# A change to a kernel

A Trainium2 kernel in raw Bass. Each change is traced through the code before it is run; then its result is given, and at the end why.

## The inputs

The reference program's inputs, by name, type and shape:

~~~text
L0_attn_hidden_states: float32 [2, 1024, 256]
L0_attn_Wq: float32 [2048, 256]
L0_attn_Wk: float32 [512, 256]
L0_attn_Wv: float32 [512, 256]
L0_attn_Wo: float32 [256, 2048]
L0_ffn_gate_w: float32 [64, 256]
L0_ffn_w_gate_up: float32 [64, 352, 256]
L0_ffn_w_down: float32 [64, 256, 176]
L0_ffn_ws_gate_up: float32 [704, 256]
L0_ffn_ws_down: float32 [256, 352]
~~~

## The kernel

This version passes the check below. Parts that the changes do not touch are left out, as marked.

~~~python
from contextlib import ExitStack
import numpy as np
import concourse.bass as bass
from concourse import mybir
F32 = mybir.dt.float32
F32R = mybir.dt.float32r
BF16 = mybir.dt.bfloat16
I32 = mybir.dt.int32
U32 = mybir.dt.uint32
ALU = mybir.AluOpType
ACT = mybir.ActivationFunctionType
AX = mybir.AxisListType
P = 128
B, S, H = 2, 1024, 256
# ... lines 15 to 19 left out
TILES = T // P
BT = S // P
WCOLS = (GROUP + 2) * HD
EPS_LN = 1e-5
E, TOPK, FFN = 64, 6, 176
SHARED = 2
WAYS = TOPK
# ... lines 27 to 33 left out
MAX_BLOCKS = T * TOPK // BLK + E - 1
# ... lines 35 to 39 left out
GT = 4
GROUPS = TILES // GT
EARLY = BT
LATE = TILES - EARLY
NORMED = EARLY + 4
# ... lines 45 to 63 left out
Q_COLS, KV_COLS = slice(0, GROUP * HD), slice(GROUP * HD, WCOLS)
# ... lines 65 to 67 left out
SPLIT_W = [-16, 16]
SPLIT_WO = [2, 34]
TURNED_V_ROUNDS = ROUNDS
EXCHANGED_ROUNDS = 3
EARLY_DVE = {(1, 55): [(0, "stats", 0), (0, "stats", 1)], (1, 57): [(0, "stats", 2)], (1, 58): [(0, "stats", 3)],
             (1, 59): [(0, "moments", 0), (0, "moments", 1)], (1, 61): [(0, "inverse", 0)], (1, 62): [(0, "norm", 0)],
             (1, 63): [(0, "norm", 1), (0, "norm", 2)], (2, 3): [(0, "norm", 3)], (2, 7): [(1, "stats", 0)],
             (2, 11): [(1, "stats", 1)], (2, 15): [(1, "stats", 2)], (2, 18): [(1, "stats", 3)],
             (2, 19): [(1, "moments", 0), (1, "moments", 1)], (2, 21): [(0, "top", 0)], (2, 22): [(0, "top", 1)],
# ... lines 77 to 102 stand in the diff
                                               + [2 * STEPS + 55 + 2 * f for f in range(SENDS // 2 - 2)]
                                               + [3 * STEPS + 41 + 2 * f for f in range(GT)]
                                               + [3 * STEPS + 48 + f for f in range(SENDS // 2 - GT)])}
def early_at(schedule, k, n):
    for way_in in ((k, n), (k - 1, n + STEPS), (k + 1, n - STEPS)):
        if way_in in schedule:
            return schedule[way_in]
    return None
def fill_of(f):
# ... lines 112 to 115 left out
def early_bank(k, n):
    for kind, uses in (("turn", EARLY_TURN), ("logits", EARLY_LOGITS), ("place", EARLY_PLACE)):
        if early_at(uses, k, n) is not None and not (kind != "place" and beside_scores(n)):
            return kind, early_at(uses, k, n)
# ... lines 120 to 129 left out
def score_cols(n):
    at_col, spans = score_spans(n)
    return slice(at_col, at_col + spans[-1][1])
# ... lines 133 to 143 left out
def fill_at(n, first):
    if first and n in (STEPS + FILLS["T"][0], STEPS + FILLS["K"][0]):
        return ("K" if n == STEPS + FILLS["T"][0] else "T"), len(FILLS["K"])
    for kind, positions in FILLS.items():
        if at(positions, n) is not None:
# ... lines 149 to 152 left out
def runs(i, per, first, last):
    return i is not None and not (first and i < per) and not (last and i >= per)
# ... lines 155 to 163 left out
def attention(nc, dram, resid, consts):
    with ExitStack() as ctx:
        def sb(name, shape, dt=F32):
            return ctx.enter_context(nc.sbuf_tensor(name, shape, dt))
        def sem(name):
            return ctx.enter_context(nc.semaphore(name))
# ... lines 170 to 182 left out
        pt_hi, pt_lo = pair_of("pt_hi", [P, BT, 2 * P], F32R), pair_of("pt_lo", [P, BT, 2 * P], F32R)
        cos, sin = sb("cos", [P, S]), sb("sin", [P, S])
        probs = sb("probs", [P, 2, S])
        v_turning = sb("v_turning", [P, HALF])
        rows = sb("early_rows", [P, RING_ROWS, ROW])
        neg_max, row_sum, row_inv = sb("neg_max", [P, 4]), sb("row_sum", [P, 16]), sb("row_inv", [P, 16])
        empty = sb("empty", [P, ROW])
        ident_bf, causal = sb("ident_bf", [P, P], BF16), sb("causal", [P, P], BF16)
# ... lines 191 to 208 stand in the diff
        proj_ps = ctx.enter_context(nc.psum_tensor("proj_ps", [P, 512], F32))
        tables_in, resid_in = sem("tables_in"), sem("resid_in")
        x_in, w_in, wo_in, empty_out = sem("x_in"), sem("w_in"), sem("wo_in"), [sem(f"empty_out{g}") for g in range(GROUPS)]
        consts_made, const_step = sem("consts_made"), sem("const_step")
        x_hi_made, x_split = sem("x_hi_made"), sem("x_split")
        w_hi_made, w_split = sem("w_hi_made"), sem("w_split")
        first_hi_made, first_split = sem("first_hi_made"), sem("first_split")
        wo_hi_made, wo_split = sem("wo_hi_made"), sem("wo_split")
        filled = {kind: sem(f"filled_{kind}") for kind in ("rope", "T", "V", "O")}
        v_taken = sem("v_taken")
        proj_taken, cos_made, sin_made = sem("proj_taken"), sem("cos_made"), sem("sin_made")
        turn_made, turn_hi_made, turn_split = sem("turn_made"), sem("turn_hi_made"), sem("turn_split")
        v_hi_made, v_split, resid_added = sem("v_hi_made"), sem("v_split"), sem("resid_added")
        scored, max_made, exped, inv_made = sem("scored"), sem("max_made"), sem("exped"), sem("inv_made")
        transposed, pt_hi_made, pt_split = sem("transposed"), sem("pt_hi_made"), sem("pt_split")
        o_summed, o_hi_made, o_split = sem("o_summed"), sem("o_hi_made"), sem("o_split")
        early_consts, gate_in = sem("early_consts"), sem("early_gate_in")
        stats_made, moments_made, variance_made = sem("early_stats_made"), sem("early_moments_made"), sem("early_variance_made")
        deviation_made, inv_dev_made, normed = sem("early_deviation_made"), sem("early_inv_dev_made"), sem("early_normed")
        turned_x, xt_made, logits_made, logits_taken = sem("early_turned"), sem("early_xt_made"), sem("early_logits_made"), sem("early_logits_taken")
# ... lines 229 to 235 stand in the diff
            return len(FILLS[kind])
        def w_cols(kind, i):
            head = {"K": GROUP, "V": GROUP + 1, "T": GROUP + 1}.get(kind, i % GROUP)
            return slice(head * HD, (head + 1) * HD)
        def half(kind, i):
            return i // GROUP % 2 if kind == "Q" else i % 2
        def kv_of(kind, i):
            return i // (2 * GROUP) % 2 if kind == "Q" else i // 2 % 2
# ... lines 244 to 247 left out
        def turned_into(kind, i):
            if kind == "K":
                cols = slice(half(kind, i) * HALF, (half(kind, i) + 1) * HALF)
# ... lines 251 to 257 left out
        def lower_parts(eng, ops, k, n, first, last):
            i = x_part(k, n, first, last)
            if i is not None:
                cols = slice(i % 2 * HALF, (i % 2 + 1) * HALF)
# ... lines 262 to 284 left out
        def _(sp):
            def body(k, first, last):
                def kv_at(i):
                    return (k + i // SPLITS) % (NKV // KV_ROUND) * KV_ROUND + i % SPLITS
                for step in range(FIRST, FIRST + STEPS):
                    n = step + LOAD_AHEAD
                    i = x_part(k, n, first, last)
                    if i is not None:
# ... lines 293 to 307 left out
                    if first and step == FIRST + STEPS - 1:
                        sp.dma_start(resid[:], dram["x"].rearrange("(i p) c -> p i c", p=P)).then_inc(resid_in, 16)
# ... lines 310 to 318 left out
                    if not first and step % EMPTY_EVERY == 0:
                        c = (k * STEPS + step) // EMPTY_EVERY + -FIRST // EMPTY_EVERY
                        sp.wait_ge(scored, now(k, STEPS, step - 8))
                        sp.dma_start(dram["empty"][c], empty[0:AREAS, :].unsqueeze(1).broadcast_to([AREAS, EMPTY_ROWS, ROW])).then_inc(empty_out[c * GROUPS // EMPTY_DMAS], 16)
# ... lines 323 to 329 left out
        def _(pool):
# ... lines 331 to 353 left out
            pool.iota(expert_ids[:], [[1, E]], base=0, channel_multiplier=0,
# ... lines 355 to 360 left out
            pool.iota(goes_with[:, :, :, 0], [[P * WAYS, EARLY], [1, WAYS]], base=0, channel_multiplier=WAYS,
                      allow_small_or_imprecise_dtypes=True).then_inc(early_consts, 1)
            pool.wait_ge(early_consts, 7)
            pool.wait_ge(tables_in, 32)
            def send(f):
                g, t, way = fill_of(f)
                pool.wait_ge(rows_filled, f + 1)
                pool.wait_ge(slots_made, g * TOPK + way + 1)
                pool.wait_ge(empty_out[g], 16 * EMPTY_DMAS // GROUPS)
                pool.indirect_dma_start(
                    out=dram["rows"], out_offset=bass.IndirectOffsetOnAxis(ap=slots_int[:, t, way:way + 1], axis=0),
# ... lines 372 to 377 stand in the diff
                    if use and use[0] in "KQ" and runs(use[1], per(use[0]), first, last):
                        if not (first and n < STEPS):
                            turn_low(pool, nc.gpsimd, k, *use)
                        made["split"] += 1
                    use = fill_at(n - 1, first)
                    if use and use[0] in "KQ" and runs(use[1], per(use[0]), first, last):
                        r = rope_of(*use)
                        pos = slice(half(*use) * HALF, (half(*use) + 1) * HALF)
                        pool.wait_ge(proj_taken, now(k, len(ROPES), r + 1))
                        if exchanged(k, *use):
# ... lines 388 to 396 left out
                            nc.gpsimd.tensor_tensor(turned[r % 2][0:64], taken[r % 2][64:128], cos[64:128, pos], ALU.mult).then_inc(cos_made, 1)
                            pool.wait_ge(cos_made, 2 * now(k, len(ROPES), r) + 1)
                            nc.gpsimd.tensor_tensor(turned[r % 2][64:128], taken[r % 2][0:64], cos[0:64, pos], ALU.mult).then_inc(cos_made, 1)
                            pool.wait_ge(cos_made, 2 * now(k, len(ROPES), r + 1))
                        else:
                            pool.wait_ge(turn_split, now(k, len(ROPES), r - 1))
                            nc.gpsimd.tensor_tensor(turned[r % 2][:], taken[r % 2][:], cos[:, pos], ALU.mult).then_inc(cos_made, 2)
                            pool.wait_ge(cos_made, 2 * now(k, len(ROPES), r + 1))
                        made["turn"] += 1
                        pool.wait_ge(sin_made, now(k, len(ROPES), r + 1))
                        nc.gpsimd.tensor_tensor(turned[r % 2][:], turned[r % 2][:], turn_sin[r % 2][:],
                                                ALU.add).then_inc(turn_made, 1)
                    if not first:
                        lower_parts(pool, nc.gpsimd, k, n, first, last)
                        made["x"] += x_part(k, n, first, last) is not None
                        for name, positions in (("w", SPLIT_W), ("wo", SPLIT_WO)):
# ... lines 413 to 418 stand in the diff
        @block.scalar
        def _(act):
            act.sem_inc(x_hi_made, SPLITS)
            act.sem_inc(w_hi_made, SPLITS)
            act.sem_inc(wo_hi_made, SPLITS)
            act.sem_inc(proj_taken, len(ROPES))
            act.sem_inc(turn_hi_made, len(ROPES))
            act.sem_inc(v_hi_made, per("V"))
            act.sem_inc(v_taken, per("T"))
# ... lines 428 to 430 left out
            def body(k, first, last):
                for n in range(FIRST, FIRST + STEPS):
# ... lines 433 to 481 left out
                    if i is not None:
# ... lines 483 to 499 left out
                    g = early_at(EARLY_DEVIATION, k, n)
                    if g is not None:
                        tiles = slice(GT * g, GT * (g + 1))
                        act.wait_ge(variance_made, g + 1)
                        nc.scalar.activation(deviation[:, tiles], deviation[:, tiles], ACT.Sqrt).then_inc(deviation_made, 1)
                    turn = early_at(EARLY_TURN, k, n - 1)
                    if turn is not None:
# ... lines 507 to 510 left out
                        if g > 0:
                            act.wait_ge(slots_made, TOPK * g)
                        nc.scalar.activation(xt[:, :, 2 * h * P:2 * (h + 1) * P].rearrange("p k (i t) -> p k i t", i=2),
                                             turn_bank(n - 1).rearrange("p (i k t) -> p k i t", k=HK, i=2), ACT.Copy).then_inc(xt_made, 1)
                    g = early_at(EARLY_LOGITS, k, n - 1)
                    if g is not None:
                        act.wait_ge(logits_made, g + 1)
                        nc.scalar.activation(logits, turn_bank(n - 1)[:, 0:GT * E].rearrange("p (i e) -> p i e", e=E),
                                             ACT.Copy).then_inc(logits_taken, 1)
                    g = early_at(EARLY_EXP, k, n)
                    if g is not None:
                        act.wait_ge(shifted_made, g + 1)
                        nc.scalar.activation(logits, logits, ACT.Exp)
                        nc.scalar.activation(exp_top[:], exp_top[:], ACT.Exp).then_inc(exps_made, 1)
                    if k * STEPS + n in EARLY_FILL:
                        f = EARLY_FILL[k * STEPS + n]
                        g, t, way = fill_of(f)
                        act.wait_ge(weights_made, g + 1)
# ... lines 529 to 531 left out
                        nc.scalar.activation(rows[:, f % RING_ROWS, 0:H], resid[:, t, :], ACT.Copy)
# ... lines 533 to 536 left out
        def _(dve):
# ... lines 538 to 545 left out
            def then(ins):
                steps[0] += 1
                ins.then_inc(early_step, 1)
                dve.wait_ge(early_step, steps[0])
            def route(k, n):
                g = early_at(EARLY_PLACE, k, n - 1)
                if g is not None:
                    dve.wait_ge(placed, g + 1)
                    if g > 0:
                        dve.wait_ge(base_moved, g)
                        dve.wait_ge(slots_made, TOPK * g)
                    dve.tensor_tensor(slot_of, proj_ps[:, 0:GT * E].rearrange("p (i e) -> p i e", e=E),
                                      base[:].unsqueeze(1).broadcast_to([P, GT, E]), ALU.add).then_inc(slot_of_made, 1)
                    dve.wait_ge(slot_of_made, g + 1)
                    dve.tensor_tensor(base[:], proj_ps[:, GT * E:(GT + 1) * E], base[:], ALU.add).then_inc(base_moved, 1)
                for g, part, i in early_at(EARLY_DVE, k, n) or []:
                    route_part(g, part, i)
            def route_part(g, part, i):
# ... lines 564 to 575 stand in the diff
                if part == "inverse":
                    dve.wait_ge(deviation_made, g + 1)
                    dve.reciprocal(inv_dev[:, tiles], deviation[:, tiles]).then_inc(inv_dev_made, 1)
                if part == "norm":
                    t = GT * g + i
                    dve.wait_ge(inv_dev_made, g + 1)
                    dve.tensor_scalar(resid[:, t, :], resid[:, t, :], moments[:, t, 0:1], inv_dev[:, t:t + 1],
                                      ALU.subtract, ALU.mult).then_inc(normed, 1)
                if part == "top":
                    dve.wait_ge(logits_taken, g + 1)
                    for t in (2 * i, 2 * i + 1):
                        dve.max(top[:, t, :], logits[:, t, :]).then_inc(top_made, 1)
                if part == "ids":
                    dve.wait_ge(top_made, GT * (g + 1))
                    for t in (2 * i, 2 * i + 1):
                        dve.max_index(top_at[:, t, :], top[:, t, :], logits[:, t, :]).then_inc(ids_made, 1)
                if part == "mask":
                    if i == 0:
                        dve.wait_ge(ids_made, GT * (g + 1))
# ... lines 595 to 604 stand in the diff
                    dve.tensor_tensor(logits, logits, top[:, :, 0:1].broadcast_to([P, GT, E]), ALU.subtract)
                    dve.tensor_tensor(exp_top[:], top[:, :, 0:TOPK], top[:, :, 0:1].broadcast_to([P, GT, TOPK]),
                                      ALU.subtract).then_inc(shifted_made, 1)
                if part == "weigh" and i == 0:
                    dve.wait_ge(exps_made, g + 1)
                    dve.tensor_reduce(sum_all[:], logits, AX.X, ALU.add)
                    then(dve.tensor_reduce(sum_top[:], exp_top[:], AX.X, ALU.add))
                if part == "weigh" and i == 1:
                    then(dve.scalar_tensor_tensor(out=sum_top[:], in0=sum_all[:], scalar=EPS_TOPK, in1=sum_top[:],
                                                  op0=ALU.mult, op1=ALU.add))
                    then(dve.reciprocal(sum_top[:], sum_top[:]))
# ... lines 616 to 630 stand in the diff
                dve.wait_ge(proj_taken, now(k, len(ROPES), r + 1))
                dve.wait_ge(turn_made, now(k, len(ROPES), r - 1))
                if k < 0:
                    dve.wait_ge(tables_in, 32)
                if exchanged(k, kind, i):
                    nc.vector.tensor_tensor(turn_sin[r % 2][:], taken[r % 2][:], sin[:, pos], ALU.mult).then_inc(sin_made, 1)
                else:
                    nc.vector.tensor_tensor(turn_sin[r % 2][0:64], taken[r % 2][64:128], sin[64:128, pos], ALU.mult)
                    nc.vector.tensor_tensor(turn_sin[r % 2][64:128], taken[r % 2][0:64], sin[0:64, pos],
                                            ALU.mult).then_inc(sin_made, 1)
            def body(k, first, last):
                for n in range(FIRST, FIRST + STEPS):
# ... lines 643 to 646 left out
                    if runs(m, STEPS, first, last):
                        for i, (a, z) in enumerate(chunks(m)):
                            c = chunks_before(m) + i
                            part = (slice(None), slice(a, z), slice(P * (m % 2), P * (m % 2) + P))
                            dve.wait_ge(pt_hi_made, now(k, CHUNKS, c + 1))
                            nc.vector.tensor_tensor(pt_lo[m // 2 % 2][part],
                                                    pt_ps[c % 2][:, 0:P * (z - a)].rearrange("p (k q) -> p k q", q=P),
                                                    pt_hi[m // 2 % 2][part].bitcast(F32), ALU.subtract).then_inc(pt_split, 1)
                    j = (n - 6) // 2
                    if n % 2 == 0 and runs(j, PAIRS, first, last):
                        part = (slice(None), slice(256 * (j % 2), 256 * (j % 2) + 256))
                        dve.wait_ge(o_hi_made, now(k, PAIRS, j + 1))
                        nc.vector.tensor_tensor(o_lo[j // 2 % 2][part], o_ps[:, 0:256], o_hi[j // 2 % 2][part].bitcast(F32),
# ... lines 660 to 664 left out
                    if n % 4 == 1 and runs(q, QUADS, first, last):
                        dve.wait_ge(exped, now(k, STEPS, 4 * q + 4))
                        cols = slice(q % 4 * 4, q % 4 * 4 + 4)
                        nc.vector.reciprocal(row_inv[:, cols], row_sum[:, cols]).then_inc(inv_made, 1)
                    use = fill_at(n - 1, first)
                    if use and use[0] == "O" and runs(use[1], per("O"), first, last):
# ... lines 671 to 673 left out
                        for t in range(2):
                            tile = 4 * (i // 8 % 2) + 2 * (i % 2) + t
                            col = 4 * (i // 2 % 4) + 2 * (i % 2) + t
                            row = resid[:].rearrange("p i c -> p (i c)")[:, bass.ds(k // (NKV // KV_ROUND) * (BT * H) + tile * H, H)]
                            ins = nc.vector.scalar_tensor_tensor(out=row, in0=proj_ps[:, t * H:(t + 1) * H],
                                                                 scalar=row_inv[:, col:col + 1], in1=row,
                                                                 op0=ALU.mult, op1=ALU.add)
# ... lines 681 to 689 left out
                    if runs(n, STEPS, first, last):
                        dve.wait_ge(scored, now(k, STEPS, n + 1))
                        nc.vector.tensor_reduce(neg_max[:, n % 4:n % 4 + 1], scores_ps[n % 2][:, score_cols(n)],
                                                AX.X, ALU.max, negate=True).then_inc(max_made, 1)
# ... lines 694 to 700 left out
        def _(pe):
# ... lines 702 to 714 left out
            def body(k, first, last):
                def bank_free(n):
# ... lines 717 to 729 left out
                    elif use[0] == "logits":
# ... lines 731 to 741 left out
                def fill(n, kind, i):
                    bank_free(n)
                    u = kv_of(kind, i)
                    if kind == "O":
# ... lines 746 to 750 left out
                        for t in range(2):
                            tok = slice((a * 2 + t) * P, (a * 2 + t + 1) * P)
# ... lines 753 to 771 left out
                    if kind == "V":
                        for t in range(4):
                            tok = slice((4 * half(kind, i) + t) * P, (4 * half(kind, i) + t + 1) * P)
# ... lines 775 to 779 left out
                    tok = slice(half(kind, i) * HALF, (half(kind, i) + 1) * HALF)
# ... lines 781 to 784 left out
                for n in range(FIRST, FIRST + STEPS):
                    if runs(n, STEPS, first, last):
# ... lines 787 to 793 left out
                        qt = (slice(None), slice(P * (n % 4), P * (n % 4) + P))
                        at_col, spans = score_spans(n)
                        for c0, c1 in spans:
                            keys = slice(c0, c1)
# ... lines 798 to 816 left out
                    if runs(j, PAIRS, first, last):
# ... lines 818 to 823 left out
                        for t in (range(count // 2) if n % 2 == 0 else range(count // 2, count)):
                            q0 = P if t == count - 1 else 0
                            qs = slice(q0, 2 * P)
# ... lines 827 to 833 left out
                    turn = early_at(EARLY_TURN, k, n)
                    if turn is not None:
# ... lines 836 to 839 left out
                        for t in range(2):
                            for c in range(HK):
                                mm = nc.tensor.transpose(turn_bank(n)[:, (t * HK + c) * P:(t * HK + c + 1) * P],
                                                         resid[:, GT * g + 2 * h + t, c * P:(c + 1) * P], ident[:])
                        mm.then_inc(turned_x, 1)
                    g = early_at(EARLY_LOGITS, k, n)
                    if g is not None:
# ... lines 847 to 855 left out
                    g = early_at(EARLY_PLACE, k, n)
                    if g is not None:
                        bank_free(n)
                        pe.wait_ge(mask_made, g + 1)
                        pe.wait_ge(early_consts, 7)
                        for t in range(GT):
                            out = proj_ps[:, t * E:(t + 1) * E]
                            nc.tensor.matmul(out, before[:], mask[:, t, :], start=True, stop=(t == 0))
                            for u in range(t):
                                nc.tensor.matmul(out, ones[:], mask[:, u, :], start=False, stop=(u == t - 1))
                        for t in range(GT):
                            mm = nc.tensor.matmul(proj_ps[:, GT * E:(GT + 1) * E], ones[:], mask[:, t, :],
# ... lines 868 to 872 left out
def feed_forward(nc, dram, resid, consts, out):
    with ExitStack() as ctx:
        def sb(name, shape, dt=F32):
            return ctx.enter_context(nc.sbuf_tensor(name, shape, dt))
        def sem(name):
            return ctx.enter_context(nc.semaphore(name))
        ident = consts["ident"]
        before, ones, base = consts["before"], consts["ones"], consts["base"]
        expert_ids, gate = consts["expert_ids"], consts["gate"]
# ... lines 882 to 887 left out
        exp_top = sb("exp_top", [P, LATE, TOPK])
        sum_all, sum_top = sb("sum_all", [P, LATE]), sb("sum_top", [P, LATE])
        chosen = sb("chosen", [P, TOPK, LATE, E], BF16)
        mask = sb("mask", [P, 2, LATE, E], BF16)
        area = sb("area", [P, E])
        counts, counts_int = sb("counts", [P, E]), sb("counts_int", [P, E], I32)
        blocks, blocks_to = sb("blocks", [P, E]), sb("blocks_to", [P, E])
        one_row = sb("one_row", [P, E])
        slot_of = sb("slot_of", [P, LATE, E])
        late_product = sb("product", [P, LATE, E])
        slots, slots_int = sb("slots", [P, LATE, TOPK]), sb("slots_int", [P, LATE, TOPK], I32)
# ... lines 899 to 901 left out
        started, owner, owner_int = sb("started", [P, E]), sb("owner", [P, 1]), sb("owner_int", [P, 1], I32)
        passed, owner_start = sb("passed", [P, E]), sb("owner_start", [P, 1])
        row_block, row_block_int = sb("row_block", [P, 1]), sb("row_block_int", [P, 1], I32)
        block_triples, block_triples_int = sb("triples", [P, 1]), sb("triples_int", [P, 1], I32)
# ... lines 906 to 921 left out
        moments_made, late_deviation_made, late_normed = sem("moments_made"), sem("late_deviation_made"), sem("late_normed")
        xt_turned, xt_made, logits_made = sem("xt_turned"), sem("xt_made"), sem("logits_made")
        shifted_made, exps_made = sem("shifted_made"), sem("exps_made")
        mask_made, places_made = sem("mask_made"), sem("places_made")
        slots_made, table_made = sem("slots_made"), sem("table_made")
# ... lines 927 to 939 left out
        def in_space(at_col, middle, width):
            cols = [slice(at_col + i * middle * width, at_col + (i + 1) * middle * width) for i in range(3)]
# ... lines 942 to 945 left out
        y_sb, dest, weight = in_space(6 * 2 * BLK, SUB, H), three("dest", [P, SUB], I32), three("weight", [P, SUB])
# ... lines 947 to 950 left out
        stats, moments = sb("stats2", [P, TILES, 6]), sb("moments2", [P, TILES, 2])
# ... lines 952 to 972 left out
        def triples_of(eng):
            eng.wait_ge(table_in, 16)
            return eng.value_load(table[0:1, 2 * P:2 * P + 1], min_val=T * TOPK // BLK // 3, max_val=(MAX_BLOCKS + 1) // 3)
        def block_of(i, u):
            return 3 * i + u, u % 3, i + u // 3 + 1
        def store(act, g):
            act.wait_ge(normed, closing[g].stop)
            tiles = slice(closing[g].start, closing[g].stop)
            act.dma_start(out_tiles[tiles].rearrange("i p c -> p i c"), resid[:, tiles, :]).then_inc(out_done, 16)
# ... lines 982 to 985 left out
        def late(g):
            return slice(g * GT, (g + 1) * GT)
# ... lines 988 to 990 left out
        def _(sp):
# ... lines 992 to 1016 left out
            sp.wait_ge(sent, 16 * TOPK * LATE)
# ... lines 1018 to 1032 left out
        def _(pool):
# ... lines 1034 to 1046 left out
            pool.iota(late_goes_with[:, :, :, 0], [[P * WAYS, LATE], [1, WAYS]], base=EARLY * P * WAYS, channel_multiplier=WAYS,
# ... lines 1048 to 1052 left out
            for i in (1, 3):
                pool.tensor_copy(rows[:, i, :, 0:H],
                                 resid[:, EARLY + i, :].unsqueeze(1).broadcast_to([P, WAYS, H])).then_inc(rows_filled_pool, 1)
            for g in range(LATE // GT):
                pool.wait_ge(rows_ready, g + 1)
                for j in range(TOPK):
                    pool.wait_ge(slots_made, g * TOPK + j + 1)
                    for i in range(g * GT, (g + 1) * GT):
                        pool.indirect_dma_start(
                            out=dram["rows"], out_offset=bass.IndirectOffsetOnAxis(ap=slots_int[:, i, j:j + 1], axis=0),
# ... lines 1063 to 1092 left out
            pool.wait_ge(sent, 16 * TOPK * LATE)
# ... lines 1094 to 1114 left out
            for t in range(TILES):
                pool.wait_ge(parts_in[t % RING], 16 * (t // RING + 1))
                pool.tensor_tensor(resid[:, t, :], resid[:, t, :], parts[t % RING][:, PE_WAYS, :],
                                   ALU.add).then_inc(pool_summed, 1)
        @block.scalar
        def _(act):
# ... lines 1121 to 1132 left out
            def fill_rows(i):
                act.activation(rows[:, i, :, 0:H], resid[:, EARLY + i, :].unsqueeze(1).broadcast_to([P, WAYS, H]),
# ... lines 1135 to 1146 left out
            act.wait_ge(moments_made, 1)
# ... lines 1148 to 1194 left out
            def weigh(i, u):
# ... lines 1196 to 1211 left out
            with act.Fori(0, triples) as i:
                for u in range(1, 4):
# ... lines 1214 to 1218 left out
                    weigh(i, u - 1)
            hidden_upper(triples, 0)
            weigh(triples, 0)
            for g in range(len(closing)):
                act.wait_ge(variance_made, g + 1)
                tiles = slice(closing[g].start, closing[g].stop)
                nc.scalar.activation(deviation[:, tiles], deviation[:, tiles], ACT.Sqrt).then_inc(deviation_made, 1)
                act.wait_ge(scales_made, g + 1)
                for t in closing[g]:
                    nc.scalar.activation(resid[:, t, :], resid[:, t, :], ACT.Identity, scale=inv_dev[:, t:t + 1],
# ... lines 1229 to 1231 left out
        def _(dve):
# ... lines 1233 to 1239 left out
            def then(ins):
                steps[0] += 1
                ins.then_inc(dve_step, 1)
                dve.wait_ge(dve_step, steps[0])
            dve.sem_inc(shared_hidden_made, 3)
            dve.sem_inc(shared_added, 3)
            def shared_hide(n):
                dve.wait_ge(shared_silu_made, done(n))
                dve.wait_ge(shared_downed, done(n // 2, 2))
                dve.tensor_tensor(shared_hidden[n % 4][:], shared_silu[n % 2][:, 0, :], shared_gate_up_ps[n % 2][:, BLK:2 * BLK], ALU.mult)
                at = n % SHARED * UP_AT
                dve.tensor_tensor(shared_tails[n // 2 % 2][at:at + TAIL], shared_silu[n % 2][0:TAIL, 1, :],
                                  tail_of(n)[UP_AT:UP_AT + TAIL, 0:BLK], ALU.mult).then_inc(shared_hidden_made, 1)
            def shared_add(chunk):
                dve.wait_ge(shared_downed, done(chunk))
                tok = resid[:].rearrange("p i c -> p (i c)")[:, chunk * (2 * H):(chunk + 1) * (2 * H)]
                dve.tensor_tensor(tok, shared_y_ps[chunk % 2], tok, ALU.add).then_inc(shared_added, 1)
            def moments_of(g):
                for i in range(g * GT, (g + 1) * GT):
                    ins = dve.bn_stats(late_stats[:, i, :], resid[:, EARLY + i, :])
                then(ins)
                for i in range(g * GT, (g + 1) * GT):
                    ins = dve.bn_aggr(late_moments[:, i, :], late_stats[:, i, :])
                then(ins)
                dve.tensor_scalar(late_deviation[:, late(g)], late_moments[:, late(g), 1], EPS_LN, None,
                                  ALU.add).then_inc(moments_made, 1)
            def norms(g):
                dve.wait_ge(late_deviation_made, 1)
                then(dve.reciprocal(late_inv_dev[:, late(g)], late_deviation[:, late(g)]))
                for i in range(g * GT, (g + 1) * GT):
                    dve.tensor_scalar(resid[:, EARLY + i, :], resid[:, EARLY + i, :], late_moments[:, i, 0:1], late_inv_dev[:, i:i + 1],
                                      ALU.subtract, ALU.mult).then_inc(late_normed, 1)
            def logits_of(i):
                return logits_ps[i // GT][:, i % GT * E:(i % GT + 1) * E]
            def tops(g):
# ... lines 1275 to 1278 left out
                dve.tensor_tensor(shifted[:, late(g)], logits_ps[g][:, 0:GT * E].rearrange("p (i e) -> p i e", e=E),
                                  top[:, late(g), 0:1].broadcast_to([P, GT, E]), ALU.subtract)
                dve.tensor_tensor(exp_top[:, late(g)], top[:, late(g), 0:TOPK],
                                  top[:, late(g), 0:1].broadcast_to([P, GT, TOPK]), ALU.subtract).then_inc(shifted_made, 1)
# ... lines 1283 to 1288 left out
            def choices(g):
                for j in range(TOPK):
                    ins = dve.tensor_tensor(chosen[:, j, late(g)], expert_ids[:].unsqueeze(1).broadcast_to([P, GT, E]),
                                            top_id[:, late(g), j:j + 1].broadcast_to([P, GT, E]), ALU.is_equal)
                then(ins)
            def masks(g):
                then(dve.tensor_tensor(mask[:, 1, late(g)], chosen[:, 0, late(g)], chosen[:, 1, late(g)], ALU.add))
                for j in range(2, TOPK):
                    ins = dve.tensor_tensor(mask[:, j % 2, late(g)], mask[:, (j - 1) % 2, late(g)], chosen[:, j, late(g)], ALU.add)
                    then(ins)
                dve.sem_inc(mask_made, 1)
            def weights(g):
                dve.wait_ge(exps_made, 2 * (g + 1))
                dve.tensor_reduce(sum_all[:, late(g)], exp_all[:, late(g)], AX.X, ALU.add)
                then(dve.tensor_reduce(sum_top[:, late(g)], exp_top[:, late(g)], AX.X, ALU.add))
                then(dve.scalar_tensor_tensor(out=sum_top[:, late(g)], in0=sum_all[:, late(g)], scalar=EPS_TOPK,
                                              in1=sum_top[:, late(g)], op0=ALU.mult, op1=ALU.add))
                then(dve.reciprocal(sum_top[:, late(g)], sum_top[:, late(g)]))
                then(dve.tensor_tensor(late_goes_with[:, late(g), 0:TOPK, 1], exp_top[:, late(g)],
                                       sum_top[:, late(g)].unsqueeze(2).broadcast_to([P, GT, TOPK]), ALU.mult))
# ... lines 1309 to 1312 left out
            def places(g):
                dve.wait_ge(places_made, g + 1)
                then(dve.tensor_tensor(slot_of[:, late(g)], places_ps[g].rearrange("p (i e) -> p i e", e=E),
                                       base[:].unsqueeze(1).broadcast_to([P, GT, E]), ALU.add))
            def slot(g, j):
                then(dve.tensor_tensor(late_product[:, late(g)], chosen[:, j, late(g)], slot_of[:, late(g)], ALU.mult))
                then(dve.tensor_reduce(slots[:, late(g), j], late_product[:, late(g)], AX.X, ALU.add))
                dve.tensor_copy(slots_int[:, late(g), j], slots[:, late(g), j]).then_inc(slots_made, 1)
            def table_chain():
                then(dve.tensor_tensor(base[:], base[:], area[:], ALU.subtract))
                then(dve.scalar_tensor_tensor(out=counts[:], in0=counts_ps[:, 0:E], scalar=float(BLK - 1), in1=base[:],
                                              op0=ALU.add, op1=ALU.add))
                then(dve.tensor_copy(counts_int[:], counts[:]))
                then(dve.tensor_scalar(counts_int[:], counts_int[:], BLK.bit_length() - 1, None, ALU.logical_shift_right))
                then(dve.tensor_copy(blocks[:], counts_int[:]))
                then(dve.tensor_tensor_scan(blocks_to[:], one_row[:], blocks[:], 0.0, ALU.mult, ALU.add))
                then(dve.tensor_tensor(started[:], blocks_to[:], blocks[:], ALU.subtract))
                then(dve.tensor_scalar(passed[:], started[:], block_id[:], None, ALU.is_le))
                dve.tensor_reduce(owner[:], passed[:], AX.X, ALU.add)
                then(dve.tensor_tensor(started[:], started[:], passed[:], ALU.mult))
                then(dve.tensor_reduce(owner_start[:], started[:], AX.X, ALU.max))
                then(dve.tensor_scalar(owner[:], owner[:], 1.0, None, ALU.subtract))
                dve.tensor_copy(owner_int[:], owner[:])
                then(dve.scalar_tensor_tensor(out=row_block[:], in0=owner[:], scalar=float(CAP // BLK), in1=block_id[:],
                                              op0=ALU.mult, op1=ALU.add))
                then(dve.tensor_tensor(row_block[:], row_block[:], owner_start[:], ALU.subtract))
                then(dve.tensor_copy(row_block_int[:], row_block[:]))
                then(dve.tensor_scalar(block_triples[:], blocks_to[:, E - 1:E], 171.0, 171.0, ALU.mult, ALU.add))
# ... lines 1341 to 1354 left out
            slot(0, 0)
            notes(0)
            slot(0, 1)
            shared_hide(1)
            ids(1)
            slot(0, 2)
# ... lines 1361 to 1363 left out
            slot(0, 3)
            slot(0, 4)
# ... lines 1366 to 1368 left out
            slot(0, 5)
            places(1)
            notes(1)
            slot(1, 0)
            shared_hide(4)
            slot(1, 1)
            shared_hide(5)
            shared_add(1)
            slot(1, 2)
            slot(1, 3)
            shared_hide(6)
            slot(1, 4)
            slot(1, 5)
# ... lines 1382 to 1398 left out
            def note(i, u):
# ... lines 1400 to 1402 left out
                dve.tensor_reduce(goes_with[buf][:], x_in[buf][:, :, H:ROW].unsqueeze(3), AX.X, ALU.max).then_inc(noted, 1)
# ... lines 1404 to 1408 left out
            def hide(i, u):
# ... lines 1410 to 1412 left out
                dve.tensor_tensor(hidden[buf][:, 0, :], silu[buf][:, 0, :], gate_up_ps[buf][:, BLK:2 * BLK], ALU.mult)
                dve.tensor_tensor(hidden[buf][0:TAIL, 1, :], silu[buf][0:TAIL, 1, :], tail_ps[buf][UP_AT:UP_AT + TAIL, 0:BLK],
                                  ALU.mult).then_inc(hidden_made, 1)
# ... lines 1416 to 1446 left out
            def scales(g):
                tiles = slice(closing[g].start, closing[g].stop)
                dve.wait_ge(deviation_made, g + 1)
                then(dve.reciprocal(inv_dev[:, tiles], deviation[:, tiles]))
                dve.scalar_tensor_tensor(out=shift[:, tiles], in0=moments[:, tiles, 0], scalar=-1.0, in1=inv_dev[:, tiles],
                                         op0=ALU.mult, op1=ALU.mult).then_inc(scales_made, 1)
            for t in range(TILES):
                dve.wait_ge(parts_in[t % RING], 16 * (t // RING + 1))
                dve.wait_ge(pool_summed, t + 1)
                dve.tensor_tensor(resid[:, t, :], resid[:, t, :], parts[t % RING][:, PE_WAYS + 1, :],
                                  ALU.add).then_inc(parts_used, 1)
                dve.wait_ge(parts_used, t + 1)
                dve.wait_ge(summed, t + 1)
                dve.tensor_tensor(resid[:, t, :], resid[:, t, :], gate_up_ps[t % 3][:, 0:H], ALU.add).then_inc(sum_taken, 1)
                dve.wait_ge(sum_taken, t + 1)
                then(dve.bn_stats(stats[:, t, :], resid[:, t, :]))
                then(dve.bn_aggr(moments[:, t, :], stats[:, t, :]))
                g = next(g for g in range(len(closing)) if t in closing[g])
                if t == closing[g][-1]:
                    tiles = slice(closing[g].start, closing[g].stop)
                    dve.tensor_scalar(deviation[:, tiles], moments[:, tiles, 1], EPS_LN, None, ALU.add).then_inc(variance_made, 1)
# ... lines 1468 to 1471 left out
        def _(pe):
# ... lines 1473 to 1477 left out
            def late_turn(j):
                if j >= NORMED // 2:
                    pe.wait_ge(late_normed, 2 * j - NORMED + 2)
                if turned_at(j) >= 2:
                    pe.wait_ge(xt_made, turned_at(j) - 1)
                for i in range(2):
                    for k in range(HK):
                        mm = nc.tensor.transpose(xt_ps[turned_at(j) % 2][:, (i * HK + k) * P:(i * HK + k + 1) * P],
                                                 resid[:, 2 * j + i, k * P:(k + 1) * P], ident[:])
# ... lines 1487 to 1497 left out
            def shared_down(chunk):
# ... lines 1499 to 1502 left out
                for t in range(SUB):
                    tok = slice(t * P, (t + 1) * P)
# ... lines 1505 to 1509 left out
            def logits(g):
                for i in range(g * GT, (g + 1) * GT):
                    pe.wait_ge(xt_made, turned_at((EARLY + i) // 2) + 1)
                    tok = slice((EARLY + i) * P, (EARLY + i + 1) * P)
# ... lines 1514 to 1517 left out
            picks = mask[:, (TOPK - 1) % 2]
            def places(g):
                pe.wait_ge(shared_hidden_made, done(g))
                pe.wait_ge(mask_made, g + 1)
# ... lines 1522 to 1533 left out
            logits(0)
# ... lines 1535 to 1538 left out
            logits(1)
# ... lines 1540 to 1574 left out
            def down(i, u):
# ... lines 1576 to 1579 left out
                for s in range(SUB):
                    tok, y = slice(s * P, (s + 1) * P), y_ps[:, s * H:(s + 1) * H]
# ... lines 1582 to 1615 left out
def build(nc, dram, out):
    with ExitStack() as ctx:
        resid = ctx.enter_context(nc.sbuf_tensor("resid", [P, TILES, H], F32))
        consts = {"ident": ctx.enter_context(nc.sbuf_tensor("ident", [P, P], F32)),
                  "table": ctx.enter_context(nc.sbuf_tensor("table", [1, 2 * P + 1], I32)),
                  "before": ctx.enter_context(nc.sbuf_tensor("before", [P, P], BF16)),
                  "ones": ctx.enter_context(nc.sbuf_tensor("ones", [P, P], BF16)),
                  "base": ctx.enter_context(nc.sbuf_tensor("base", [P, E], F32)),
                  "expert_ids": ctx.enter_context(nc.sbuf_tensor("expert_ids", [P, E], F32)),
                  "gate": ctx.enter_context(nc.sbuf_tensor("gate", [P, HK, E], F32)),
                  "w_raw": ctx.enter_context(nc.sbuf_tensor("w_raw", [P, HK, WCOLS], F32)),
                  "wo_raw": ctx.enter_context(nc.sbuf_tensor("wo_raw", [P, GROUP, H], F32)),
                  "shared_in": ctx.enter_context(nc.semaphore("shared_in"))}
        attention(nc, dram, resid, consts)
        feed_forward(nc, dram, resid, consts, out)
def kernel(**inputs):
# ... lines 1632 to 1664 left out
    dram["table"] = nc.dram_tensor("table_dram", (2 * P + 1, 1), I32, kind="Internal").ap()
# ... lines 1666 to 1670 left out
~~~

## The check

Each version is built for the chip and then run in the instruction-level simulator with its race detector on. The run must end, and the outputs must be finite and agree with the reference within bounds. A version can fail by a data race, a semaphore race, a deadlock, NaN or inf, wrong values, a read of memory that it has not written, or a refusal by the build. The simulator fills memory that was never written with NaN and refuses most reads of bytes that still belong to an earlier tile.

## Change 1, to the kernel above

~~~diff
--- before.py
+++ after.py
@@ -77,26 +77,22 @@
              (2, 23): [(0, "ids", 0), (0, "ids", 1)], (2, 25): [(0, "mask", 0)], (2, 26): [(0, "mask", 1)],
              (2, 27): [(0, "mask", 2), (0, "mask", 3)], (2, 29): [(0, "mask", 4)], (2, 30): [(0, "mask", 5)],
              (2, 31): [(0, "shift", 0), (1, "inverse", 0)], (2, 35): [(0, "weigh", 0)], (2, 39): [(0, "weigh", 1)],
-             (2, 43): [(0, "slot", 0)], (2, 47): [(0, "slot", 1)], (2, 50): [(0, "slot", 2)],
-             (2, 51): [(0, "slot", 3), (0, "slot", 4)], (2, 53): [(0, "slot", 5)], (2, 54): [(0, "slot", 6)],
-             (2, 55): [(0, "slot", 7), (0, "slot", 8)], (2, 57): [(0, "slot", 9)], (2, 58): [(0, "slot", 10)],
-             (2, 59): [(0, "slot", 11), (1, "norm", 0)], (2, 61): [(1, "norm", 1)], (2, 62): [(1, "norm", 2)],
+             (2, 59): [(1, "norm", 0)], (2, 61): [(1, "norm", 1)], (2, 62): [(1, "norm", 2)],
              (2, 63): [(1, "norm", 3)], (3, 18): [(1, "top", 0)], (3, 19): [(1, "top", 1), (1, "ids", 0)],
              (3, 21): [(1, "ids", 1)], (3, 22): [(1, "mask", 0)], (3, 23): [(1, "mask", 1), (1, "mask", 2)],
              (3, 25): [(1, "mask", 3)], (3, 26): [(1, "mask", 4)], (3, 27): [(1, "mask", 5), (1, "shift", 0)],
-             (3, 29): [(1, "weigh", 0)], (3, 30): [(1, "weigh", 1)], (3, 35): [(1, "slot", 0)],
-             (3, 39): [(1, "slot", 1)], (3, 43): [(1, "slot", 2)], (3, 47): [(1, "slot", 3)],
-             (3, 50): [(1, "slot", 4)], (3, 51): [(1, "slot", 5), (1, "slot", 6)], (3, 53): [(1, "slot", 7)],
-             (3, 54): [(1, "slot", 8)], (3, 55): [(1, "slot", 9), (1, "slot", 10)], (3, 57): [(1, "slot", 11)],
-             (3, 58): [(2, "stats", 0), (2, "stats", 1)], (3, 59): [(2, "stats", 2), (2, "stats", 3)],
-             (3, 60): [(2, "moments", 0), (2, "moments", 1)], (3, 62): [(2, "inverse", 0)],
-             (3, 63): [(2, "norm", 0), (2, "norm", 1)], (3, 64): [(2, "norm", 2)], (3, 65): [(2, "norm", 3)]}
+             (3, 29): [(1, "weigh", 0)], (3, 30): [(1, "weigh", 1)], (3, 58): [(2, "stats", 0), (2, "stats", 1)],
+             (3, 59): [(2, "stats", 2), (2, "stats", 3)], (3, 60): [(2, "moments", 0), (2, "moments", 1)],
+             (3, 62): [(2, "inverse", 0)], (3, 63): [(2, "norm", 0), (2, "norm", 1)], (3, 64): [(2, "norm", 2)],
+             (3, 65): [(2, "norm", 3)]}
 EARLY_DEVIATION = {(1, 60): 0, (2, 20): 1, (3, 61): 2}
 EARLY_EXP = {(2, 32): 0, (3, 28): 1}
 EARLY_TURN = {(2, 3): (0, 0), (2, 9): (0, 1), (2, 63): (1, 0), (3, 3): (1, 1)}
 EARLY_LOGITS = {(2, 13): 0, (3, 13): 1}
 EARLY_PLACE = {(2, 31): 0, (3, 31): 1}
 BESIDE_COPIED = {(2, 17): (2, 1), (3, 17): (4, 2)}
+EARLY_SLOT = {(2, 48): (0, 0), (2, 50): (0, 1), (2, 52): (0, 2), (2, 54): (0, 3), (2, 56): (0, 4), (2, 58): (0, 5),
+              (3, 34): (1, 0), (3, 46): (1, 1), (3, 50): (1, 2), (3, 52): (1, 3), (3, 54): (1, 4), (3, 58): (1, 5)}
 RING_ROWS = 4
 SENDS = EARLY * WAYS
 EARLY_FILL = {step: f for f, step in enumerate([2 * STEPS + 50, 2 * STEPS + 51]
@@ -191,18 +187,21 @@
         ident = consts["ident"]
         before, ones, base = consts["before"], consts["ones"], consts["base"]
         expert_ids, gate = consts["expert_ids"], consts["gate"]
-        stats, moments = sb("early_stats", [P, NORMED, 6]), sb("early_moments", [P, NORMED, 2])
+        stats, moments = sb("early_stats", [P, GT, 6]), sb("early_moments", [P, NORMED, 2])
         deviation, inv_dev = sb("early_deviation", [P, NORMED]), sb("early_inv_dev", [P, NORMED])
-        mask, picked = sb("early_mask", [P, GT, E], BF16), sb("early_picked", [P, GT, E], BF16)
+        mask, chosen_first = sb("early_mask", [P, GT, E], BF16), sb("early_chosen", [P, 2, GT, E], BF16)
         top, top_at = sb("early_top", [P, GT, 8]), sb("early_top_at", [P, GT, 8], U32)
         top_ids, exp_top = [sb(f"early_top_id{g}", [P, GT, 8]) for g in range(2)], sb("early_exp_top", [P, GT, TOPK])
         sum_all, sum_top = sb("early_sum_all", [P, GT]), sb("early_sum_top", [P, GT])
         goes_with = sb("early_goes_with", [P, EARLY, WAYS, 2])
-        slots, slots_int = sb("early_slots", [P, GT, TOPK]), sb("early_slots_int", [P, EARLY, TOPK], I32)
+        slots_int = sb("early_slots_int", [P, EARLY, TOPK], I32)
         x_raw_flat = x_raw[:].rearrange("p k t -> p (k t)")
         xt = x_raw_flat[:, 0:HK * GT * P].rearrange("p (k t) -> p k t", k=HK)
         logits = x_raw_flat[:, 0:GT * E].rearrange("p (i e) -> p i e", e=E)
         slot_of = x_raw_flat[:, GT * E:2 * GT * E].rearrange("p (i e) -> p i e", e=E)
+        at_slot = logits
+        chosen_last = x_raw_flat[:, 2 * GT * E:4 * GT * E].bitcast(BF16).rearrange("p (j i e) -> p j i e", j=TOPK - 2, e=E)
+        chosen = [chosen_first[:, j] for j in range(2)] + [chosen_last[:, j] for j in range(TOPK - 2)]
         scores_ps = [ctx.enter_context(nc.psum_tensor(f"scores{i}", [P, S], F32)) for i in range(2)]
         pt_ps = [ctx.enter_context(nc.psum_tensor(f"pt{i}", [P, 512], F32)) for i in range(2)]
         o_ps = ctx.enter_context(nc.psum_tensor("o_ps", [P, 512], F32))
@@ -229,7 +228,7 @@
         top_made, ids_made, mask_made = sem("early_top_made"), sem("early_ids_made"), sem("early_mask_made")
         shifted_made, exps_made, weights_made = sem("early_shifted_made"), sem("early_exps_made"), sem("early_weights_made")
         placed, slot_of_made, base_moved = sem("early_placed"), sem("early_slot_of_made"), sem("early_base_moved")
-        slots_made, early_step = sem("early_slots_made"), sem("early_step")
+        slots_made, early_step, slot_step = sem("early_slots_made"), sem("early_step"), sem("early_slot_step")
         rows_filled, rows_sent = sem("early_rows_filled"), [sem(f"early_rows_sent{b}") for b in range(RING_ROWS)]
         block = ctx.enter_context(nc.Block())
         def per(kind):
@@ -372,6 +371,21 @@
                     in_=rows[:, f % RING_ROWS, :], in_offset=None, bounds_check=ROWS - 1,
                     oob_is_err=False).then_inc(rows_sent[f % RING_ROWS], 16)
                 made[f % RING_ROWS] += 1
+            def slot(g, j):
+                tiles = slice(GT * g, GT * (g + 1))
+                pool.wait_ge(mask_made, g + 1)
+                pool.wait_ge(slot_of_made, g + 1)
+                pool.wait_ge(weights_made, g + 1)
+                done_steps = E.bit_length() * (g * TOPK + j)
+                pool.tensor_tensor(at_slot, chosen[j], slot_of, ALU.mult).then_inc(slot_step, 1)
+                pool.wait_ge(slot_step, done_steps + 1)
+                for halving in range(E.bit_length() - 1):
+                    some = E >> (halving + 1)
+                    pool.tensor_tensor(at_slot[:, :, 0:some], at_slot[:, :, 0:some], at_slot[:, :, some:2 * some],
+                                       ALU.add).then_inc(slot_step, 1)
+                    pool.wait_ge(slot_step, done_steps + 2 + halving)
+                pool.tensor_copy(slots_int[:, tiles, j], at_slot[:, :, 0]).then_inc(slots_made, 1)
+                pool.wait_ge(slots_made, g * TOPK + j + 1)
             def body(k, first, last):
                 for n in range(FIRST, FIRST + STEPS):
                     use = fill_at(n - 3, first)
@@ -413,6 +427,8 @@
                             made[name] += runs(at(positions, n), SPLITS, first, last)
                     if k * STEPS + n - 1 in EARLY_FILL:
                         send(EARLY_FILL[k * STEPS + n - 1])
+                    if early_at(EARLY_SLOT, k, n) is not None:
+                        slot(*early_at(EARLY_SLOT, k, n))
             run_rounds(pool, body)
             for b in range(RING_ROWS):
                 pool.wait_ge(rows_sent[b], 16 * SENDS // RING_ROWS)
@@ -564,12 +580,14 @@
                 tiles = slice(GT * g, GT * (g + 1))
                 if part == "stats":
                     t = GT * g + i
+                    if g > 0:
+                        dve.wait_ge(moments_made, GT * g)
                     dve.wait_ge(resid_added, now(1 if g < 2 else 3, per("O"), per("O") * (g % 2 + 3) // 4))
-                    dve.bn_stats(stats[:, t, :], resid[:, t, :]).then_inc(stats_made, 1)
+                    dve.bn_stats(stats[:, i, :], resid[:, t, :]).then_inc(stats_made, 1)
                 if part == "moments":
                     dve.wait_ge(stats_made, GT * (g + 1))
                     for t in range(GT * g + 2 * i, GT * g + 2 * i + 2):
-                        dve.bn_aggr(moments[:, t, :], stats[:, t, :]).then_inc(moments_made, 1)
+                        dve.bn_aggr(moments[:, t, :], stats[:, t - GT * g, :]).then_inc(moments_made, 1)
                     if i == 1:
                         dve.wait_ge(moments_made, GT * (g + 1))
                         dve.tensor_scalar(deviation[:, tiles], moments[:, tiles, 1], EPS_LN, None, ALU.add).then_inc(variance_made, 1)
@@ -595,10 +613,11 @@
                         then(dve.tensor_copy(top_ids[g][:], top_at[:]))
                         if g > 0:
                             dve.wait_ge(placed, g)
-                    then(dve.tensor_tensor(picked[:] if i > 0 else mask[:], expert_ids[:].unsqueeze(1).broadcast_to([P, GT, E]),
+                            dve.wait_ge(slots_made, TOPK * g)
+                    then(dve.tensor_tensor(chosen[i], expert_ids[:].unsqueeze(1).broadcast_to([P, GT, E]),
                                            top_ids[g][:, :, i:i + 1].broadcast_to([P, GT, E]), ALU.is_equal))
                     if i > 0:
-                        then(dve.tensor_tensor(mask[:], mask[:], picked[:], ALU.add))
+                        then(dve.tensor_tensor(mask[:], chosen[0] if i == 1 else mask[:], chosen[i], ALU.add))
                     if i == TOPK - 1:
                         dve.sem_inc(mask_made, 1)
                 if part == "shift":
@@ -616,15 +635,6 @@
                     dve.wait_ge(early_consts, 7)
                     dve.tensor_tensor(goes_with[:, tiles, :, 1], exp_top[:],
                                       sum_top[:].unsqueeze(2).broadcast_to([P, GT, TOPK]), ALU.mult).then_inc(weights_made, 1)
-                if part == "slot":
-                    j = i // 2
-                    if i % 2 == 0:
-                        then(dve.tensor_tensor(logits, expert_ids[:].unsqueeze(1).broadcast_to([P, GT, E]),
-                                               top_ids[g][:, :, j:j + 1].broadcast_to([P, GT, E]), ALU.is_equal))
-                        then(dve.tensor_tensor(logits, logits, slot_of, ALU.mult))
-                    else:
-                        then(dve.tensor_reduce(slots[:, :, j], logits, AX.X, ALU.add))
-                        dve.tensor_copy(slots_int[:, tiles, j], slots[:, :, j]).then_inc(slots_made, 1)
             def turn_by_sine(k, kind, i):
                 r = rope_of(kind, i)
                 pos = slice(half(kind, i) * HALF, (half(kind, i) + 1) * HALF)
~~~

### Trace

1. The hunks in order.
   - `EARLY_DVE` loses every `"slot"` entry; `EARLY_SLOT` gives twelve Pool positions, (2,48) to (3,58).
   - Buffers: `early_stats` shrinks to [P, GT, 6]; `picked` becomes `chosen_first` [P, 2, GT, E] bf16; `slots` goes; `at_slot` aliases `logits`; `chosen_last` is a bf16 view of `x_raw` columns 512 to 1023.
   - New semaphore `slot_step`.
   - Pool gains `slot(g, j)` and a call after `send` in `body`.
   - DVE `stats` uses index `i` and a wait on `moments_made`; `moments` reads `t - GT * g`.
   - DVE `mask` writes `chosen[i]`, waits on `slots_made`, and sums into `mask`.
   - The DVE `slot` part is removed.

2. Shapes of the views. GT*E = 256. `logits` and `at_slot` are columns 0:256, `slot_of` 256:512, `chosen_last` 512:1024. 512 fp32 words are 1024 bf16 elements, equal to 4 x 4 x 64, so `rearrange` with j=4, e=64 leaves i=4. `xt` is 2*4*128 = 1024 columns, so the new view stays inside a range the early path already owned. The start is a multiple of 4 bytes. `chosen` has 2 + 4 = 6 entries. Whether the width-changing `bitcast` is accepted is not shown by a printed line, but the counts agree with such a reading.

3. Does `chosen_last` overwrite `xt` while PE reads it? PE reads `xt` for the logits and raises `logits_made`; ACT waits for it and raises `logits_taken`; DVE `top` waits `logits_taken`, `ids` waits `top_made`, and `mask` i=0 waits `ids_made, GT * (g + 1)`. Only then do `chosen[2..5]` get written. That chain closes it for both groups.

4. Does ACT overwrite `chosen_last` of group 0 with `xt` of group 1? `EARLY_TURN` (2,63) makes ACT copy at (2,64), after `if g > 0: act.wait_ge(slots_made, TOPK * g)`, which is 6. `slots_made` reaches 6 on completion of the last Pool `tensor_copy` of slot(0,5), and each earlier Pool read was waited for. The wait covers all six products, `slot_of` and `at_slot` too.

5. Can Pool write `at_slot` while DVE or ACT still uses `logits`? Exp writes `logits`, and `exps_made` follows on its strict FIFO queue. DVE `weigh` reads it in `tensor_reduce(sum_all[:], ...)`, then several waited instructions, then `weights_made`. Pool waits `weights_made, g + 1`. The reduce is an earlier instruction on the same DVE queue, followed by `then` waits, so it precedes the increment.

6. `slot_of`: DVE writes it at (2,32) and (3,32), raising `slot_of_made`; Pool waits for g + 1. The second write has `dve.wait_ge(slots_made, TOPK * g)`, 6. Ordered both ways.

7. Run `slot`. E.bit_length() is 7, so there are six halvings: some = 32, 16, 8, 4, 2, 1. For (0,0), done_steps = 0: the product brings `slot_step` to 1, the halvings to 2..7, with waits for 1, then 2..7. For (0,1), done_steps = 7: product 8, halvings 9..14. For (1,5), 7*11 = 77: product 78, last halving 84. Each output `[0:some]` is exactly in0, and in1 `[some:2*some]` is disjoint. The sum holds one nonzero integer term, exact in fp32. The copy lands in `slots_int[:, tiles, j]`, shape [P, 4] both sides. `slots_made` becomes g*6+j+1, incremented nowhere else in print after the DVE part goes.

8. Is the operand set legal on Pool? Everything is SBUF; the Trainium skill's GPSIMD page forbids only PSUM here, and its elementwise path computes in fp32, so the bf16 by fp32 product is plain. Each core works on its own 16 partitions, and every dependent step waits on completion anyway.

9. Deadlock, since Pool now waits in `send` for its own `slots_made`. Fill steps for group 0: 50, 51, then 55, 57, ... in round 2. f=0 is sent at 51; slot(0,0) is at 48. Body of `fill_of` is left out. If four tiles share a way, f=4 is sent at 60 against slot(0,1) at 50. Group 1: f=24..27 are filled at 41, 43, 45, 47 and sent at 42..48 against slot(1,0) at 34; f=28 is sent at 49 against slot(1,1) at 46; f=32 at 53 against 50; f=36 at 57 against 52; f=40 at 61 against 54; f=44 at 65 against 58.

10. What if ways ran fastest instead? Then f=25, sent at 44, would need slot(1,1), issued at 46, and Pool would hang. The old schedule made slot 1 of group 1 only at (3,47), and `range(GT)` places exactly four fills before step 48, which fits four tiles per way. So the order in step 9 is the one the printed constants indicate.

11. Cross-engine waits. Pool at (2,48) needs DVE at (2,39) and (2,32); at (3,34) it needs DVE at (3,30) and (3,32). DVE at (3,22) needs slots_made 6 from Pool (2,58). ACT at (3,0) needs the same. All point backwards in step order, with no cycle in print.

12. `mask` part. i=0 writes `chosen[0]`; i=1 writes `mask = chosen[0] + chosen[1]`; i=2..5 add `chosen[i]`. `mask` is first written at i=1, after the `placed` wait taken at i=0, so PE's reads for group 0 are over. For g=1 the added wait for 6 slots guards `chosen_first` against Pool reads. `then` separates every step, so `mask_made` still comes last. Values stay 0 or 1.

13. `stats` now reuses four rows. For g=1, the first stats wait `moments_made` 4, reached by group 0 at (1,59); for g=2, 8, reached at (2,19). Aggregates read t - GT*g: for g=2, i=1, t = 10, 11 reads rows 2, 3. `stats_made` waits 4, 8, 12 are unchanged. NORMED = 12 gives three groups.

14. Space: picked to chosen_first is +512 bytes, stats -192, slots -96, so +224 bytes per partition. The total cannot be formed from the printed lines. One more semaphore is added; that total is also not printed.

15. Weighing. No ordering gap or count mismatch was found. The riskiest access is the new bf16 view of `x_raw` read by Pool while ACT later refills `xt`; `act.wait_ge(slots_made, TOPK * g)` closes it. Residual risk lies in the build: +224 bytes and the bitcast. The forecast is a pass.

Verdict before the run: it passes the check (chance of passing: 84 in 100).

### Result

The version passed the check.

## Why change 1 passed

A near version failed with a data race:

~~~text
RaceCondition: Serialization hazard (Pool instruction with Q7 core 4 reading SBUF partitions 64-79 then Pool instruction with Q7 core 0 reading SBUF partitions 64-79): the earlier instruction is Pool instruction #278 and engine Pool is only synchronized with Pool instructions through #277 when the current instruction issues; two Q7 cores both reading, or both writing, the same 16 SBUF partitions at the same time can corrupt data and hang the Pool engine (seen on trn2 hardware). Make the Pool engine wait for the earlier instruction's completion before it issues the current one.
Earlier instruction:
[cut]
~~~

From that version to this one:

~~~diff
--- before.py
+++ after.py
@@ -377,6 +377,4 @@
                 pool.wait_ge(slot_of_made, g + 1)
                 pool.wait_ge(weights_made, g + 1)
-                if g * TOPK + j > 0:
-                    pool.wait_ge(slots_made, g * TOPK + j)
                 done_steps = E.bit_length() * (g * TOPK + j)
                 pool.tensor_tensor(at_slot, chosen[j], slot_of, ALU.mult).then_inc(slot_step, 1)
@@ -388,4 +386,5 @@
                     pool.wait_ge(slot_step, done_steps + 2 + halving)
                 pool.tensor_copy(slots_int[:, tiles, j], at_slot[:, :, 0]).then_inc(slots_made, 1)
+                pool.wait_ge(slots_made, g * TOPK + j + 1)
             def body(k, first, last):
                 for n in range(FIRST, FIRST + STEPS):
~~~

The easiest place to break is the end of Pool's `slot`, next to Pool's rope work. `pool.tensor_copy(slots_int[:, tiles, j], at_slot[:, :, 0])` starts at partition 0, so core 4 reads partitions 64-79. A later body step may take the `exchanged` branch, whose `tensor_tensor` reads `taken[r % 2][64:128]` and `cos[64:128, pos]`. Cores are counted from the operand's start, so there core 0 reads 64-79.

The rule comes from the message: two Q7 cores must not read, or write, the same 16 partitions at once. The Trainium skill's GPSIMD page adds that consecutive Pool instructions are no barrier between cores.

Here `pool.wait_ge(slots_made, g * TOPK + j + 1)` follows the copy at once, so it completes before any other Pool instruction issues. The product and the six halvings each have their own `slot_step` wait.

The near version had only `pool.wait_ge(slots_made, g * TOPK + j)` at the start of the next `slot`, which orders slot against slot and leaves the rope work in between unguarded. Its message fits: Pool was synchronized through #277, while #278 was still open. The message does not name the two instructions; #277 is likely the last halving, #278 the copy and the later one a rope product.

On a chip. No chip run of this version is shown, and a pass in the simulator leaves that open.

The trace in hindsight. The forecast was right, but the deciding hazard was never examined. Step 7 ran the `slot_step` waits and counted `slots_made`, yet did not weigh the wait after the copy. Step 8 considered only `slot`'s own operands, which start at partition 0, and never set the copy beside Pool's products that start at 64.

The counts hold: 7 `slot_step` increments per slot, 84 in all, and +224 bytes.

Steps 9 and 10 rest on the left-out body of `fill_of`; the order was inferred. Step 2 left the width-changing `bitcast` open, and step 14 the space and semaphore totals. The pass settles these for the build and the simulated run.

To carry over. When work moves to Pool, check that its last instruction is waited for before the next Pool instruction whose operands start at another partition, since the cores are counted from the operand's start. A wait placed only before the next call of the same helper leaves the neighbours between the calls unguarded.
